# Expert-selected adapter with exact GELU, residual and layer normalisation

A Trainium2 kernel in raw Bass, and a series of changes to it. Each change is traced through the code, then its result is given.

For each of four batches the kernel reads an expert index, loads that expert's weights, and computes a down projection, GELU, an up projection, the residual sum and a layer normalisation. Operands are split into high and low float32r parts by the scalar, GpSimd and vector engines, and the tensor engine sums three products into `hid_ps` and `y_ps`, except in `down_whole`, which multiplies the unsplit operands. Most SBUF buffers have two slots chosen by `b % 2`, and every engine runs its own program, ordered against the others only by semaphores that count up over the whole run. For batches 0 to 2 the vector engine's `scale` finishes each tile and raises `norm_done`. For the last batch the scalar engine and `add_shift` on GpSimd finish tiles 0 and 1, the vector engine finishes tiles 2 and 3 under `last_norm_done`, and `store_last` stores them on the sync queue.

## The reference

~~~python
import numpy as np
import jax
import jax.numpy as jnp
def _softmax(x, axis=-1):
    return jax.nn.softmax(x, axis=axis)
def _gelu(x):
    return jax.nn.gelu(x, approximate=True)
def _silu(x):
    return jax.nn.silu(x)
def _sigmoid(x):
    return jax.nn.sigmoid(x)
def _layernorm(x, axis=-1, eps=1e-05):
    m = jnp.mean(x, axis=axis, keepdims=True)
    v = jnp.var(x, axis=axis, keepdims=True)
    return (x - m) / jnp.sqrt(v + eps)
def _scatter_add(tgt, idx, src, axis=0):
    return tgt.at[idx].add(src)
def _segment_sum(src, seg, n):
    return jax.ops.segment_sum(src, seg, n)
kernel_name = 'mk_cond_seq_d1_seqx_r4_b5667f'
def setup_inputs(seed: int=0):
    np.random.seed(seed)
    _w = jnp.asarray
    def _rec_inputs():
        import jax
        import jax.numpy as jnp
        _rk = jax.random.key(seed)
        x = -1.528e-05 + 0.9999 * jax.random.normal(jax.random.fold_in(_rk, 1), (4, 512, 512), jnp.float32)
        _lenS = 512 - jax.random.randint(jax.random.fold_in(_rk, 7), (4,), 0, max(1, 512 // 4) + 1, jnp.int32)
        _lenS2 = 512 - jax.random.randint(jax.random.fold_in(_rk, 8), (4,), 0, max(1, 512 // 4) + 1, jnp.int32)
        itok_B_1_2 = jax.random.randint(jax.random.fold_in(_rk, 11), (4,), 1, 3, jnp.int32)
        return (x, itok_B_1_2)
    x, itok_B_1_2 = _rec_inputs()
    def _L0_cond_setup():
        import jax, jax.numpy as jnp
        import numpy as np
        B, S, H = (8, 512, 512)
        BN = 256
        E = 3
        LN_EPS = 1e-05
        key = jax.random.key(seed)
        ks = jax.random.split(key, 8)
        stream = jax.random.randint(ks[0], (B,), 0, E, dtype=jnp.int32)
        hidden_states = jax.random.normal(ks[1], (B, S, H), dtype=jnp.float32)
        W_down = jax.random.normal(ks[2], (E, H, BN), dtype=jnp.float32) * 0.02
        b_down = jnp.zeros((E, BN), dtype=jnp.float32)
        W_up = jax.random.normal(ks[3], (E, BN, H), dtype=jnp.float32) * 0.02
        b_up = jnp.zeros((E, H), dtype=jnp.float32)
        ln_w = jnp.ones((E, H), dtype=jnp.float32)
        ln_b = jnp.zeros((E, H), dtype=jnp.float32)
        return {'stream': stream, 'hidden_states': hidden_states, 'W_down': W_down, 'b_down': b_down, 'W_up': W_up, 'b_up': b_up, 'ln_w': ln_w, 'ln_b': ln_b}
    _L0_cond_all = _L0_cond_setup()
    _L0_cond_in = {k: v for k, v in _L0_cond_all.items() if k in ('W_down', 'b_down', 'W_up', 'b_up', 'ln_w', 'ln_b')}
    del _L0_cond_all
    return {'x': x, 'itok_B_1_2': itok_B_1_2, 'L0_cond_W_down': _L0_cond_in['W_down'], 'L0_cond_b_down': _L0_cond_in['b_down'], 'L0_cond_W_up': _L0_cond_in['W_up'], 'L0_cond_b_up': _L0_cond_in['b_up'], 'L0_cond_ln_w': _L0_cond_in['ln_w'], 'L0_cond_ln_b': _L0_cond_in['ln_b']}
def reference(x, itok_B_1_2, L0_cond_W_down, L0_cond_b_down, L0_cond_W_up, L0_cond_b_up, L0_cond_ln_w, L0_cond_ln_b):
    import jax
    import jax.numpy as jnp
    def _L0_cond_ref(stream, hidden_states, W_down, b_down, W_up, b_up, ln_w, ln_b):
        import jax, jax.numpy as jnp
        import numpy as np
        B, S, H = (8, 512, 512)
        BN = 256
        E = 3
        LN_EPS = 1e-05
        Wd = W_down[stream]
        bd = b_down[stream]
        Wu = W_up[stream]
        bu = b_up[stream]
        g = ln_w[stream]
        b = ln_b[stream]
        residual = hidden_states
        h = jnp.einsum('bsh,bhk->bsk', hidden_states, Wd) + bd[:, None, :]
        h = jax.nn.gelu(h, approximate=False)
        h = jnp.einsum('bsk,bkh->bsh', h, Wu) + bu[:, None, :]
        h = residual + h
        mean = jnp.mean(h, axis=-1, keepdims=True)
        var = jnp.mean(jnp.square(h - mean), axis=-1, keepdims=True)
        h = (h - mean) * jax.lax.rsqrt(var + LN_EPS)
        return h * g[:, None, :] + b[:, None, :]
    x = _L0_cond_ref(itok_B_1_2, x, L0_cond_W_down, L0_cond_b_down, L0_cond_W_up, L0_cond_b_up, L0_cond_ln_w, L0_cond_ln_b)
    return x
_drawn_inputs = setup_inputs
def setup_inputs(seed=0):
    import zlib
    import numpy as np
    out = dict(_drawn_inputs(seed))
    spreads = {'L0_cond_b_down': (0.0, 0.416),
     'L0_cond_b_up': (0.0, 0.1),
     'L0_cond_ln_w': (1.0, 0.2),
     'L0_cond_ln_b': (0.0, 0.1)}
    factors = {}
    for name, (base, spread) in spreads.items():
        noise = np.random.default_rng([zlib.crc32(name.encode()), seed]).standard_normal(out[name].shape)
        drawn = base * np.exp(spread * noise) if base else spread * noise
        out[name] = jnp.asarray(drawn.astype(out[name].dtype))
    for name, factor in factors.items():
        out[name] = (out[name] * factor).astype(out[name].dtype)
    return out
~~~

## The kernel

This version passes the check below.

~~~python
from contextlib import ExitStack
import concourse.bass as bass
from concourse import mybir
F32 = mybir.dt.float32
F32R = mybir.dt.float32r
ACT = mybir.ActivationFunctionType
ALU = mybir.AluOpType
P = 128
WARM_UP_PRODUCTS = 8
EPS = 1e-5
def conditional_adapter_kernel(
    nc: bass.Bass,
    x_cols: bass.AP,
    expert_of_batch: bass.AP,
    weights: bass.AP,
    ln_rows: bass.AP,
    out: bass.AP,
):
    B, _, KT, S = x_cols.shape
    H = KT * P
    BN = (weights.shape[2] - KT) // (2 * KT * P + 1) * P
    JT = BN // P
    TT = S // P
    WD0 = JT + KT
    WU0 = WD0 + KT * BN
    WROW = WU0 + JT * H
    HALF = KT // 2
    assert WROW == weights.shape[2]
    out_rows = out.rearrange("b (p t) h -> b p t h", t=TT)
    with ExitStack() as ctx:
        def sb(name, shape, dt=F32):
            return ctx.enter_context(nc.sbuf_tensor(name, shape, dt))
        def sem(name):
            return ctx.enter_context(nc.semaphore(name))
        def pair(name):
            return [sem(f"{name}{p}") for p in range(2)]
        x_raw = sb("x_raw", [P, 2, KT, S])
        x_res = sb("x_res", [P, 2, KT, S])
        x_hi = sb("x_hi", [P, 2, KT, S], F32R)
        x_lo = sb("x_lo", [P, 2, KT, S], F32R)
        w_raw = sb("w_raw", [P, 2, WROW])
        wd_hi = sb("wd_hi", [P, 2, KT, BN], F32R)
        wd_lo = sb("wd_lo", [P, 2, KT, BN], F32R)
        wu_hi = sb("wu_hi", [P, 2, JT, H], F32R)
        wu_lo = sb("wu_lo", [P, 2, JT, H], F32R)
        hid_hi = sb("hid_hi", [P, 2, JT, S], F32R)
        hid_lo = sb("hid_lo", [P, 2, JT, S], F32R)
        ln_gb = sb("ln_gb", [P, 2, 2, H])
        result = sb("result", [P, 2, TT, H])
        stats = sb("stats", [P, 2, TT, 6])
        mean_var = sb("mean_var", [P, 2, TT, 2])
        var_eps = sb("var_eps", [P, 2, TT])
        rstd = sb("rstd", [P, 2, TT])
        minus_half = sb("minus_half", [P, TT])
        ident = sb("ident", [P, P])
        hid_ps = ctx.enter_context(nc.psum_tensor("hid_ps", [P, 2, JT, S], F32))
        y_ps = ctx.enter_context(nc.psum_tensor("y_ps", [P, TT, H], F32))
        def raw_wd(p, k0, k1):
            return w_raw[:, p, WD0 + k0 * BN:WD0 + k1 * BN].rearrange("q (k n) -> q k n", n=BN)
        def raw_wu(p, j0, j1):
            return w_raw[:, p, WU0 + j0 * H:WU0 + j1 * H].rearrange("q (j n) -> q j n", n=H)
        first_x_in = [sem(f"first_x_in{k}") for k in range(KT)]
        x_in = [[sem(f"x_in{p}{c}") for c in range(2)] for p in range(2)]
        first_wd_in = [sem(f"first_wd_in{c}") for c in range(2)]
        wd_in = pair("wd_in")
        wu_in = pair("wu_in")
        ln_in = pair("ln_in")
        stored = [[sem(f"stored{p}{c}") for c in range(2)] for p in range(2)]
        stored_last = [sem(f"stored_last{t}") for t in range(TT)]
        ident_zero = sem("ident_zero")
        ident_done = sem("ident_done")
        half_done = sem("half_done")
        x_hi_done = sem("x_hi_done")
        x_lo_done = sem("x_lo_done")
        x_res_done = sem("x_res_done")
        wd_hi_done = sem("wd_hi_done")
        wd_lo_done = sem("wd_lo_done")
        wu_hi_done = sem("wu_hi_done")
        wu_lo_done = [sem(f"wu_lo_done{j}") for j in range(JT)]
        first_x_hi_done = sem("first_x_hi_done")
        first_x_lo_done = sem("first_x_lo_done")
        first_wd_hi_done = sem("first_wd_hi_done")
        first_wd_lo_done = sem("first_wd_lo_done")
        hid_ps_done = sem("hid_ps_done")
        hid_hi_done = sem("hid_hi_done")
        hid_done = sem("hid_done")
        hid_lo_done = sem("hid_lo_done")
        res_placed = sem("res_placed")
        y_done = sem("y_done")
        stats_done = sem("stats_done")
        mean_done = sem("mean_done")
        var_done = sem("var_done")
        rstd_done = sem("rstd_done")
        centred = sem("centred")
        scaled = sem("scaled")
        norm_done = sem("norm_done")
        last_norm_done = sem("last_norm_done")
        def loaded(eng, semaphore, b):
            eng.wait_ge(semaphore, 16 * (b // 2 + 1))
        def x_loaded(eng, b, k):
            if b == 0:
                eng.wait_ge(first_x_in[k], 16)
            else:
                eng.wait_ge(x_in[b % 2][k // HALF], 16 * ((b + 1) // 2))
        block = ctx.enter_context(nc.Block())
        @block.sync
        def _(sp):
            def load_x(b, c):
                p = b % 2
                ks = slice(HALF * c, HALF * (c + 1))
                if b >= 2:
                    sp.wait_ge(x_res_done, KT * (b - 2) + HALF * (c + 1))
                    if b == 2:
                        sp.wait_ge(hid_ps_done, JT)
                    else:
                        sp.wait_ge(x_lo_done, KT * (b - 3) + HALF * (c + 1))
                sp.dma_start(x_raw[:, p, ks, :], x_cols[b, :, ks, :]).then_inc(x_in[p][c], 16)
            def row_of(e):
                return weights[bass.ds(e, 1), :, :].rearrange("e q n -> (e q) n")
            def load_wd(b, e):
                p = b % 2
                if b == 0:
                    mid = WD0 + BN
                    sp.dma_start(w_raw[:, 0, 0:mid], row_of(e)[:, 0:mid]).then_inc(first_wd_in[0], 16)
                    sp.dma_start(w_raw[:, 0, mid:WU0], row_of(e)[:, mid:WU0]).then_inc(first_wd_in[1], 16)
                    return
                if b >= 2:
                    sp.wait_ge(hid_done, JT * (b - 1))
                    if b > 2:
                        sp.wait_ge(wd_lo_done, 2 * (b - 2))
                sp.dma_start(w_raw[:, p, 0:WU0], row_of(e)[:, 0:WU0]).then_inc(wd_in[p], 16)
            def load_wu(b, e):
                p = b % 2
                if b >= 2:
                    for j in range(JT):
                        sp.wait_ge(wu_lo_done[j], b - 1)
                sp.dma_start(w_raw[:, p, WU0:WROW], row_of(e)[:, WU0:WROW]).then_inc(wu_in[p], 16)
            def load_ln(b, e):
                p = b % 2
                if b >= 2:
                    sp.wait_ge(norm_done, TT * (b - 1))
                sp.dma_start(ln_gb[:, p, :, :].rearrange("q a h -> q (a h)"),
                             ln_rows[bass.ds(e, 1), :].to_broadcast([P, 2 * H])).then_inc(ln_in[p], 16)
            def store(b):
                p = b % 2
                for t in range(0, TT, 2):
                    sp.wait_ge(norm_done, TT * b + t + 2)
                    sp.dma_start(out_rows[b, :, t:t + 2, :], result[:, p, t:t + 2, :]).then_inc(stored[p][t // 2], 16)
            def store_last():
                b, p = B - 1, (B - 1) % 2
                for t in range(TT):
                    if t < TT - 2:
                        sp.wait_ge(norm_done, TT * b + t + 1)
                    else:
                        sp.wait_ge(last_norm_done, t - TT + 3)
                    sp.dma_start(out_rows[b, :, t, :], result[:, p, t, :]).then_inc(stored_last[t], 16)
            def expert_of(b):
                return sp.value_load(expert_of_batch[0:1, b:b + 1], min_val=0, max_val=weights.shape[0] - 1)
            expert = [expert_of(0)]
            load_wd(0, expert[0])
            for k in range(HALF, KT):
                sp.dma_start(x_raw[:, 0, k, :], x_cols[0, :, k, :]).then_inc(first_x_in[k], 16)
            load_wu(0, expert[0])
            load_x(1, 0)
            load_x(1, 1)
            expert.append(expert_of(1))
            load_wd(1, expert[1])
            load_wu(1, expert[1])
            load_ln(0, expert[0])
            expert.append(expert_of(2))
            expert.append(expert_of(3))
            load_x(2, 0)
            load_x(2, 1)
            load_wd(2, expert[2])
            load_wu(2, expert[2])
            load_ln(1, expert[1])
            load_x(3, 0)
            load_x(3, 1)
            load_wd(3, expert[3])
            store(0)
            load_ln(2, expert[2])
            load_wu(3, expert[3])
            store(1)
            load_ln(3, expert[3])
            store(2)
            store_last()
            for c in range(2):
                sp.wait_ge(stored[0][c], 16 * (B // 2))
                sp.wait_ge(stored[1][c], 16 * (B // 2 - 1))
            for t in range(TT):
                sp.wait_ge(stored_last[t], 16)
        @block.gpsimd
        def _(pool):
            def lo_x(b, k):
                pool.wait_ge(x_hi_done, 2 * (b - 1) + k // 2 + 1)
                if b >= 2 and k == 0:
                    pool.wait_ge(hid_ps_done, JT * (b - 1))
                nc.gpsimd.tensor_tensor(x_lo[:, b % 2, k, :], x_raw[:, b % 2, k, :],
                                        x_hi[:, b % 2, k, :].bitcast(F32), ALU.subtract).then_inc(x_lo_done, 1)
            def lo_wd(b, c):
                pool.wait_ge(wd_hi_done, b)
                nc.gpsimd.tensor_tensor(wd_lo[:, b % 2, 2 * c:2 * c + 2, :], raw_wd(b % 2, 2 * c, 2 * c + 2),
                                        wd_hi[:, b % 2, 2 * c:2 * c + 2, :].bitcast(F32),
                                        ALU.subtract).then_inc(wd_lo_done, 1)
            def lo_wu(b, j):
                pool.wait_ge(wu_hi_done, b + 1)
                if b >= 2:
                    pool.wait_ge(y_done, TT * (b - 1))
                nc.gpsimd.tensor_tensor(wu_lo[:, b % 2, j, :], raw_wu(b % 2, j, j + 1)[:, 0, :],
                                        wu_hi[:, b % 2, j, :].bitcast(F32), ALU.subtract).then_inc(wu_lo_done[j], 1)
            def inverse_std(b, t0, t1):
                pool.wait_ge(var_done, TT * b + t1)
                nc.gpsimd.tensor_tensor(rstd[:, b % 2, t0:t1], var_eps[:, b % 2, t0:t1], minus_half[:, t0:t1],
                                        ALU.pow).then_inc(rstd_done, t1 - t0)
            def add_shift(b, t):
                p = b % 2
                pool.wait_ge(scaled, t + 1)
                nc.gpsimd.tensor_tensor(result[:, p, t, :], result[:, p, t, :], ln_gb[:, p, 1, :],
                                        ALU.add).then_inc(norm_done, 1)
            nc.gpsimd.memset(ident[:], 0.0).then_inc(ident_zero, 1)
            nc.gpsimd.memset(minus_half[:], -0.5).then_inc(half_done, 1)
            pool.wait_ge(ident_zero, 1)
            nc.gpsimd.affine_select(out=ident[:], in_=ident[:], compare_op=ALU.not_equal, fill=1.0, base=0,
                                    pattern=[[-1, P]], channel_multiplier=1).then_inc(ident_done, 1)
            pool.wait_ge(half_done, 1)
            pool.wait_ge(first_wd_hi_done, 1)
            nc.gpsimd.tensor_tensor(wd_lo[:, 0, :, P:BN], raw_wd(0, 0, KT)[:, :, P:BN],
                                    wd_hi[:, 0, :, P:BN].bitcast(F32), ALU.subtract).then_inc(first_wd_lo_done, 1)
            lo_wu(0, 0)
            for b in range(B):
                more = b + 1 < B
                if more:
                    lo_x(b + 1, 0)
                if b:
                    inverse_std(b - 1, 0, 2)
                if more:
                    lo_x(b + 1, 1)
                    lo_wd(b + 1, 0)
                if b:
                    inverse_std(b - 1, 2, TT)
                if more:
                    lo_wd(b + 1, 1)
                    lo_x(b + 1, 2)
                    lo_x(b + 1, 3)
                    lo_wu(b + 1, 0)
            for t in range(TT):
                inverse_std(B - 1, t, t + 1)
                if 1 <= t < TT - 1:
                    add_shift(B - 1, t - 1)
        @block.scalar
        def _(act):
            def hi_x(b, c):
                p = b % 2
                x_loaded(act, b, HALF * c)
                if b >= 2 and c == 0:
                    act.wait_ge(hid_ps_done, JT * (b - 1))
                nc.scalar.activation(x_hi[:, p, 2 * c:2 * c + 2, :], x_raw[:, p, 2 * c:2 * c + 2, :],
                                     ACT.Copy).then_inc(x_hi_done, 1)
            def wd_loaded(b):
                if b == 0:
                    act.wait_ge(first_wd_in[0], 16)
                    act.wait_ge(first_wd_in[1], 16)
                else:
                    act.wait_ge(wd_in[b % 2], 16 * ((b + 1) // 2))
            def hi_wd(b):
                p = b % 2
                wd_loaded(b)
                nc.scalar.activation(wd_hi[:, p, :, :], raw_wd(p, 0, KT), ACT.Copy).then_inc(wd_hi_done, 1)
            def first_hi_wd():
                wd_loaded(0)
                nc.scalar.activation(wd_hi[:, 0, :, P:BN], raw_wd(0, 0, KT)[:, :, P:BN],
                                     ACT.Copy).then_inc(first_wd_hi_done, 1)
            def hi_wu(b):
                p = b % 2
                loaded(act, wu_in[p], b)
                if b >= 2:
                    act.wait_ge(y_done, TT * (b - 1))
                nc.scalar.activation(wu_hi[:, p, :, :], raw_wu(p, 0, JT), ACT.Copy).then_inc(wu_hi_done, 1)
            def residual(b):
                p = b % 2
                wd_loaded(b)
                if b >= 2:
                    act.wait_ge(res_placed, TT * (b - 1))
                for k in range(KT):
                    x_loaded(act, b, k)
                    nc.scalar.activation(x_res[:, p, k, :], x_raw[:, p, k, :], ACT.Identity,
                                         bias=w_raw[:, p, JT + k:JT + k + 1]).then_inc(x_res_done, 1)
            def gelu(b, j):
                p = b % 2
                act.wait_ge(hid_ps_done, JT * b + j + 1)
                nc.scalar.activation(hid_hi[:, p, j, :], hid_ps[:, p, j, :], ACT.Gelu,
                                     bias=w_raw[:, p, j:j + 1]).then_inc(hid_hi_done, 1)
                nc.scalar.activation(hid_ps[:, p, j, :], hid_ps[:, p, j, :], ACT.Gelu,
                                     bias=w_raw[:, p, j:j + 1]).then_inc(hid_done, 1)
            def scale(b, t):
                p = b % 2
                act.wait_ge(rstd_done, TT * b + t + 1)
                act.wait_ge(centred, TT * b + t + 1)
                nc.scalar.activation(result[:, p, t, :], result[:, p, t, :], ACT.Copy,
                                     scale=rstd[:, p, t:t + 1]).then_inc(scaled, 1)
            for k in range(HALF):
                act.dma_start(x_raw[:, 0, k, :], x_cols[0, :, k, :]).then_inc(first_x_in[k], 16)
            def gelu_half(b, half, j):
                p = b % 2
                q = p if half == 0 else 1 - p
                tokens = slice(half * S // 2, (half + 1) * S // 2)
                act.wait_ge(hid_ps_done, JT * (b + half) + j + 1)
                nc.scalar.activation(hid_hi[:, p, j, tokens], hid_ps[:, q, j, 0:S // 2], ACT.Gelu,
                                     bias=w_raw[:, p, j:j + 1]).then_inc(hid_hi_done, 1)
                nc.scalar.activation(hid_ps[:, q, j, 0:S // 2], hid_ps[:, q, j, 0:S // 2], ACT.Gelu,
                                     bias=w_raw[:, p, j:j + 1]).then_inc(hid_done, 1)
            nc.scalar.preload_act_table(ACT.Gelu)
            first_hi_wd()
            residual(0)
            hi_wu(0)
            for b in range(B - 1):
                hi_x(b + 1, 0)
                if b == 0:
                    gelu(b, 0)
                    gelu(b, 1)
                    hi_wd(b + 1)
                    hi_x(b + 1, 1)
                    hi_wu(b + 1)
                else:
                    hi_wd(b + 1)
                    hi_x(b + 1, 1)
                    gelu(b, 0)
                    hi_wu(b + 1)
                    gelu(b, 1)
                residual(b + 1)
            for half in range(2):
                for j in range(JT):
                    gelu_half(B - 1, half, j)
            for t in range(TT - 2):
                scale(B - 1, t)
        @block.vector
        def _(dve):
            def first_split_x():
                for k in range(KT):
                    x_loaded(dve, 0, k)
                    nc.vector.tensor_copy(x_hi[:, 0, k, :], x_raw[:, 0, k, :]).then_inc(first_x_hi_done, 1)
                    dve.wait_ge(first_x_hi_done, k + 1)
                    nc.vector.tensor_tensor(x_lo[:, 0, k, :], x_raw[:, 0, k, :], x_hi[:, 0, k, :].bitcast(F32),
                                            ALU.subtract).then_inc(first_x_lo_done, 1)
            def lo_hidden(b, j):
                p = b % 2
                dve.wait_ge(hid_done, JT * b + j + 1)
                nc.vector.tensor_tensor(hid_lo[:, p, j, :], hid_ps[:, p, j, :], hid_hi[:, p, j, :].bitcast(F32),
                                        ALU.subtract).then_inc(hid_lo_done, 1)
            def lo_hidden_half(b, half, j):
                p = b % 2
                q = p if half == 0 else 1 - p
                tokens = slice(half * S // 2, (half + 1) * S // 2)
                dve.wait_ge(hid_done, JT * (b + half) + j + 1)
                nc.vector.tensor_tensor(hid_lo[:, p, j, tokens], hid_ps[:, q, j, 0:S // 2],
                                        hid_hi[:, p, j, tokens].bitcast(F32), ALU.subtract).then_inc(hid_lo_done, 1)
            def lo_wu(b, j):
                dve.wait_ge(wu_hi_done, b + 1)
                nc.vector.tensor_tensor(wu_lo[:, b % 2, j, :], raw_wu(b % 2, j, j + 1)[:, 0, :],
                                        wu_hi[:, b % 2, j, :].bitcast(F32), ALU.subtract).then_inc(wu_lo_done[j], 1)
            def tile_stats(b, t):
                dve.wait_ge(y_done, TT * b + t + 1)
                nc.vector.bn_stats(stats[:, b % 2, t, :], y_ps[:, t, :]).then_inc(stats_done, 1)
            def moments(b, t):
                n = TT * b + t + 1
                dve.wait_ge(stats_done, n)
                nc.vector.bn_aggr(mean_var[:, b % 2, t, :], stats[:, b % 2, t, :]).then_inc(mean_done, 1)
            def shift_var(b, t0, t1):
                dve.wait_ge(mean_done, TT * b + t1)
                nc.vector.tensor_scalar(var_eps[:, b % 2, t0:t1], mean_var[:, b % 2, t0:t1, 1], EPS, None,
                                        ALU.add).then_inc(var_done, t1 - t0)
            def centre(b, t):
                p = b % 2
                n = TT * b + t + 1
                dve.wait_ge(mean_done, n)
                if b >= 2:
                    dve.wait_ge(stored[p][t // 2], 16 * (b // 2))
                if t == 0:
                    loaded(dve, ln_in[p], b)
                nc.vector.scalar_tensor_tensor(out=result[:, p, t, :], in0=y_ps[:, t, :],
                                               scalar=mean_var[:, p, t, 0:1], in1=ln_gb[:, p, 0, :],
                                               op0=ALU.subtract, op1=ALU.mult).then_inc(centred, 1)
            def scale(b, t):
                p = b % 2
                n = TT * b + t + 1
                dve.wait_ge(rstd_done, n)
                dve.wait_ge(centred, n)
                done = last_norm_done if n > B * TT - 2 else norm_done
                nc.vector.scalar_tensor_tensor(out=result[:, p, t, :], in0=result[:, p, t, :],
                                               scalar=rstd[:, p, t:t + 1], in1=ln_gb[:, p, 1, :],
                                               op0=ALU.mult, op1=ALU.add).then_inc(done, 1)
            first_split_x()
            lo_wu(0, 1)
            for j in range(JT):
                lo_hidden(0, j)
            for b in range(B - 1):
                for t in range(0, TT, 2):
                    tile_stats(b, t)
                    tile_stats(b, t + 1)
                    moments(b, t)
                    moments(b, t + 1)
                    centre(b, t)
                    shift_var(b, t, t + 2)
                    centre(b, t + 1)
                if b + 1 < B - 1:
                    scale(b, 0)
                    lo_hidden(b + 1, 0)
                    scale(b, 1)
                    lo_wu(b + 1, 1)
                    lo_hidden(b + 1, 1)
                    scale(b, 2)
                    scale(b, 3)
                else:
                    lo_wu(b + 1, 1)
                    lo_hidden_half(b + 1, 0, 0)
                    lo_hidden_half(b + 1, 0, 1)
                    scale(b, 0)
                    lo_hidden_half(b + 1, 1, 0)
                    scale(b, 1)
                    scale(b, 2)
                    tile_stats(b + 1, 0)
                    moments(b + 1, 0)
                    shift_var(b + 1, 0, 1)
                    centre(b + 1, 0)
                    lo_hidden_half(b + 1, 1, 1)
                    scale(b, 3)
            b = B - 1
            for t in range(1, TT):
                tile_stats(b, t)
                moments(b, t)
                shift_var(b, t, t + 1)
                centre(b, t)
            scale(b, TT - 2)
            scale(b, TT - 1)
        @block.tensor
        def _(pe):
            def warm_up():
                pe.wait_ge(ident_done, 1)
                for _ in range(WARM_UP_PRODUCTS):
                    nc.tensor.matmul(y_ps[:, 0, 0:P], ident[:], ident[:], start=True, stop=True)
            def down_whole(b, j):
                for k in range(KT):
                    x_loaded(pe, b, k)
                    if k < 2:
                        pe.wait_ge(first_wd_in[k], 16)
                    last = nc.tensor.matmul(hid_ps[:, b % 2, j, :], raw_wd(b % 2, k, k + 1)[:, 0, j * P:(j + 1) * P],
                                            x_raw[:, b % 2, k, :], start=(k == 0), stop=(k == KT - 1))
                last.then_inc(hid_ps_done, 1)
            def down(b, j):
                p = b % 2
                cols = slice(j * P, (j + 1) * P)
                for k in range(KT):
                    if b == 0:
                        pe.wait_ge(first_wd_hi_done, 1)
                        pe.wait_ge(first_x_hi_done, k + 1)
                    elif j == 0:
                        pe.wait_ge(wd_hi_done, b)
                        pe.wait_ge(x_hi_done, 2 * (b - 1) + k // 2 + 1)
                    nc.tensor.matmul(hid_ps[:, p, j, :], wd_hi[:, p, k, cols], x_hi[:, p, k, :],
                                     start=(k == 0), stop=False)
                    if b == 0:
                        pe.wait_ge(first_x_lo_done, k + 1)
                    elif j == 0:
                        pe.wait_ge(x_lo_done, KT * (b - 1) + k + 1)
                    nc.tensor.matmul(hid_ps[:, p, j, :], wd_hi[:, p, k, cols], x_lo[:, p, k, :],
                                     start=False, stop=False)
                    if b == 0:
                        pe.wait_ge(first_wd_lo_done, 1)
                    elif j == 0 and k % 2 == 0:
                        pe.wait_ge(wd_lo_done, 2 * (b - 1) + k // 2 + 1)
                    last = nc.tensor.matmul(hid_ps[:, p, j, :], wd_lo[:, p, k, cols], x_hi[:, p, k, :],
                                            start=False, stop=(k == KT - 1))
                last.then_inc(hid_ps_done, 1)
            def down_half(b, half, j):
                p = b % 2
                q = p if half == 0 else 1 - p
                cols = slice(j * P, (j + 1) * P)
                tokens = slice(half * S // 2, (half + 1) * S // 2)
                for k in range(KT):
                    if (half, j) == (0, 0):
                        pe.wait_ge(wd_hi_done, b)
                        pe.wait_ge(x_hi_done, 2 * (b - 1) + k // 2 + 1)
                    nc.tensor.matmul(hid_ps[:, q, j, 0:S // 2], wd_hi[:, p, k, cols], x_hi[:, p, k, tokens],
                                     start=(k == 0), stop=False)
                    if (half, j) == (0, 0):
                        pe.wait_ge(x_lo_done, KT * (b - 1) + k + 1)
                    nc.tensor.matmul(hid_ps[:, q, j, 0:S // 2], wd_hi[:, p, k, cols], x_lo[:, p, k, tokens],
                                     start=False, stop=False)
                    if (half, j) == (0, 0) and k % 2 == 0:
                        pe.wait_ge(wd_lo_done, 2 * (b - 1) + k // 2 + 1)
                    last = nc.tensor.matmul(hid_ps[:, q, j, 0:S // 2], wd_lo[:, p, k, cols], x_hi[:, p, k, tokens],
                                            start=False, stop=(k == KT - 1))
                last.then_inc(hid_ps_done, 1)
            def place_residual(b, t):
                if b:
                    pe.wait_ge(centred, TT * (b - 1) + t + 1)
                for k in range(KT):
                    last = nc.tensor.matmul(y_ps[:, t, k * P:(k + 1) * P], x_res[:, b % 2, k, t * P:(t + 1) * P],
                                            ident[:], start=(k == 0), stop=False, is_transpose=True,
                                            skip_group_check=True)
                last.then_inc(res_placed, 1)
            def up(b, t, j):
                p = b % 2
                rows = slice(t * P, (t + 1) * P)
                n = JT * b + j + 1
                if b == B - 1 and t >= 2:
                    n += JT
                if t == 0 or (t == 2 and b == B - 1):
                    pe.wait_ge(hid_hi_done, n)
                    pe.wait_ge(wu_hi_done, b + 1)
                    pe.wait_ge(wu_lo_done[j], b + 1)
                nc.tensor.matmul(y_ps[:, t, :], hid_hi[:, p, j, rows], wu_hi[:, p, j, :],
                                 start=False, stop=False, skip_group_check=True)
                nc.tensor.matmul(y_ps[:, t, :], hid_hi[:, p, j, rows], wu_lo[:, p, j, :],
                                 start=False, stop=False, skip_group_check=True)
                if t == 0 or (t == 2 and b == B - 1):
                    pe.wait_ge(hid_lo_done, n)
                last = nc.tensor.matmul(y_ps[:, t, :], hid_lo[:, p, j, rows], wu_hi[:, p, j, :],
                                        start=False, stop=(j == JT - 1), skip_group_check=True)
                if j == JT - 1:
                    last.then_inc(y_done, 1)
            warm_up()
            for b in range(B - 1):
                if b == 0:
                    down_whole(b, 0)
                else:
                    down(b, 0)
                down(b, 1)
                pe.wait_ge(x_res_done, KT * (b + 1))
                for t in range(TT):
                    place_residual(b, t)
                for t, j in [(0, 0), (1, 0), (0, 1), (1, 1), (2, 0), (2, 1), (3, 0), (3, 1)]:
                    up(b, t, j)
            b = B - 1
            down_half(b, 0, 0)
            down_half(b, 0, 1)
            down_half(b, 1, 0)
            pe.wait_ge(x_res_done, KT * (b + 1))
            place_residual(b, 0)
            place_residual(b, 1)
            up(b, 0, 0)
            up(b, 0, 1)
            down_half(b, 1, 1)
            up(b, 1, 0)
            up(b, 1, 1)
            place_residual(b, 2)
            place_residual(b, 3)
            for t in (2, 3):
                for j in range(JT):
                    up(b, t, j)
def kernel(x, itok_B_1_2, L0_cond_W_down, L0_cond_b_down, L0_cond_W_up, L0_cond_b_up, L0_cond_ln_w, L0_cond_ln_b):
    import numpy as np
    import concourse.bacc as bacc
    from concourse.bass_utils import run_bass_kernel_spmd
    x = np.asarray(x)
    B, S, H = x.shape
    E, _, BN = L0_cond_W_down.shape
    kt, jt, tt = H // P, BN // P, S // P
    by_partition = lambda a, n: np.asarray(a).reshape(E, n, P, -1).transpose(0, 2, 1, 3).reshape(E, P, -1)
    arrays = {
        "x_cols": np.ascontiguousarray(x.reshape(B, P, tt, kt, P).transpose(0, 4, 3, 2, 1).reshape(B, P, kt, S)),
        "expert_of_batch": np.ascontiguousarray(np.asarray(itok_B_1_2).reshape(1, B)),
        "weights": np.concatenate([by_partition(L0_cond_b_down, jt), by_partition(L0_cond_b_up, kt),
                                   by_partition(L0_cond_W_down, kt), by_partition(L0_cond_W_up, jt)], axis=2),
        "ln_rows": np.concatenate([np.asarray(L0_cond_ln_w), np.asarray(L0_cond_ln_b)], axis=1),
    }
    nc = bacc.Bacc("TRN2", target_bir_lowering=False, num_devices=1)
    ins = [nc.dram_tensor(name, a.shape, mybir.dt.from_np(a.dtype), kind="ExternalInput").ap()
           for name, a in arrays.items()]
    out = nc.dram_tensor("out", (B, S, H), F32, kind="ExternalOutput").ap()
    conditional_adapter_kernel(nc, *ins, out)
    r = run_bass_kernel_spmd(nc, [arrays], core_ids=[0])
    return r.results[0]["out"]
~~~

## The check

Each version is built for the chip and then run in the instruction-level simulator with its race detector on. The run must end, and the outputs must be finite and agree with the reference within bounds. A version can fail by a data race (a PSUM bank conflict among them), a semaphore race, a deadlock, NaN or inf, wrong values, a read of memory that it has not written, or a refusal by the build. The simulator fills memory that was never written with NaN and refuses most reads of bytes that still belong to an earlier tile.

## Change 1, to the kernel above

~~~diff
--- before.py
+++ after.py
@@ -93,6 +93,7 @@
         rstd_done = sem("rstd_done")
         centred = sem("centred")
         scaled = sem("scaled")
+        shifted = sem("shifted")
         norm_done = sem("norm_done")
         last_norm_done = sem("last_norm_done")
         def loaded(eng, semaphore, b):
@@ -149,8 +150,14 @@
             def store_last():
                 b, p = B - 1, (B - 1) % 2
                 for t in range(TT):
+                    if t == TT - 1:
+                        for c in range(2):
+                            h = slice(c * H // 2, (c + 1) * H // 2)
+                            sp.wait_ge(last_norm_done, 2 + c)
+                            sp.dma_start(out_rows[b, :, t, h], result[:, p, t, h]).then_inc(stored_last[t], 16)
+                        continue
                     if t < TT - 2:
-                        sp.wait_ge(norm_done, TT * b + t + 1)
+                        sp.wait_ge(shifted, t + 1)
                     else:
                         sp.wait_ge(last_norm_done, t - TT + 3)
                     sp.dma_start(out_rows[b, :, t, :], result[:, p, t, :]).then_inc(stored_last[t], 16)
@@ -188,7 +195,7 @@
                 sp.wait_ge(stored[0][c], 16 * (B // 2))
                 sp.wait_ge(stored[1][c], 16 * (B // 2 - 1))
             for t in range(TT):
-                sp.wait_ge(stored_last[t], 16)
+                sp.wait_ge(stored_last[t], 32 if t == 3 else 16)
         @block.gpsimd
         def _(pool):
             def lo_x(b, k):
@@ -216,7 +223,7 @@
                 p = b % 2
                 pool.wait_ge(scaled, t + 1)
                 nc.gpsimd.tensor_tensor(result[:, p, t, :], result[:, p, t, :], ln_gb[:, p, 1, :],
-                                        ALU.add).then_inc(norm_done, 1)
+                                        ALU.add).then_inc(shifted, 1)
             nc.gpsimd.memset(ident[:], 0.0).then_inc(ident_zero, 1)
             nc.gpsimd.memset(minus_half[:], -0.5).then_inc(half_done, 1)
             pool.wait_ge(ident_zero, 1)
@@ -245,8 +252,8 @@
                     lo_wu(b + 1, 0)
             for t in range(TT):
                 inverse_std(B - 1, t, t + 1)
-                if 1 <= t < TT - 1:
-                    add_shift(B - 1, t - 1)
+                if t < TT - 2:
+                    add_shift(B - 1, t)
         @block.scalar
         def _(act):
             def hi_x(b, c):
@@ -431,7 +438,13 @@
                 shift_var(b, t, t + 1)
                 centre(b, t)
             scale(b, TT - 2)
-            scale(b, TT - 1)
+            dve.wait_ge(rstd_done, TT * B)
+            dve.wait_ge(centred, TT * B)
+            for c in range(2):
+                h = slice(c * H // 2, (c + 1) * H // 2)
+                nc.vector.scalar_tensor_tensor(out=result[:, 1, 3, h], in0=result[:, 1, 3, h],
+                                               scalar=rstd[:, 1, 3:4], in1=ln_gb[:, 1, 1, h],
+                                               op0=ALU.mult, op1=ALU.add).then_inc(last_norm_done, 1)
         @block.tensor
         def _(pe):
             def warm_up():
~~~

The change gives `add_shift` its own semaphore `shifted`, runs it one step earlier, and splits the last tile's scaling and store into two halves. Two things are to be checked: whether each wait of `store_last` on `shifted` and `last_norm_done` is met only after the bytes it stores are final, and whether the closing wait on `stored_last[3]` equals the sum of its increments.

`shifted` is raised only by `add_shift`, for t = 0 and then t = 1, so it counts 1 and 2. `store_last` waits with `sp.wait_ge(shifted, t + 1)`, that is 1 and 2. `last_norm_done` is raised by `scale(b, TT - 2)`, where n = 15 exceeds `B * TT - 2` = 14, and then by the two half writes: 1, 2, 3. The waits are 1 for tile 2 and `2 + c`, so 2 and 3, for the halves.

The Trainium skill's page "PSUM — Partial Sum Buffer" states that vector and GpSimd queues are strict FIFO and that an increment attached to an engine instruction fires on its completion. Each count therefore stands for the finished last write of the bytes stored. `norm_done` keeps only 12 vector increments, so the early `add_shift` cannot meet the wait of `store(2)` for 12.

`stored_last[3]` receives 16 from each of two half stores, 32 in all. The closing wait is `32 if t == 3 else 16`, which equals that sum, and the other three tiles have one store each and wait for 16.

Verdict: it passes the check.

Result: the version passed the check.

## Change 2, on top of change 1

~~~diff
--- before.py
+++ after.py
@@ -195,7 +195,7 @@
                 sp.wait_ge(stored[0][c], 16 * (B // 2))
                 sp.wait_ge(stored[1][c], 16 * (B // 2 - 1))
             for t in range(TT):
-                sp.wait_ge(stored_last[t], 32 if t == 3 else 16)
+                sp.wait_ge(stored_last[t], 16)
         @block.gpsimd
         def _(pool):
             def lo_x(b, k):
~~~

The change lowers the closing wait on `stored_last[3]` from 32 to 16, while the two half-tile stores of `store_last` stay as they are. Two things are to be checked: whether the waits on `last_norm_done` order each half store after its half of `result` is written, and whether a value of 16 on `stored_last[3]` shows that both half stores have landed.

On the vector queue `scale(b, TT - 2)` raises `last_norm_done` to 1, and the two half writes raise it to 2 and 3. The half stores wait with `sp.wait_ge(last_norm_done, 2 + c)`, that is 2 for columns 0 to 255 and 3 for columns 256 to 511. Each half store is thus ordered after the write of its own half.

Both half stores carry `.then_inc(stored_last[t], 16)` with t = 3, so the semaphore goes from 0 to 32. No wait on it stands between the two `dma_start` calls, and both can be in flight together. The closing loop asks for `sp.wait_ge(stored_last[t], 16)`, half of the sum.

The Trainium skill's page "DMA: Bandwidth & Descriptors" says that when two DMAs in flight share one semaphore, early engine completions of one fill the count of the other, and only the full count shows that all data landed. The value 16 is passed on the way to 32, with one half store possibly still unfinished. The wait has no single meaning, and `sync` can end before both halves of the last tile of `out` are written.

Verdict: it fails with a semaphore race.

Result: the version failed with a semaphore race.

~~~text
SemaphoreRace: SP (I-1038) waits for semaphore $123 stored_last3 >= 16, which can be met by SP (I-211) (incremented it to 16) and also by SP (I-213) (incremented it to 32): on hardware the wait may pass after either.
~~~

## Change 3, to the kernel above

~~~diff
--- before.py
+++ after.py
@@ -245,8 +245,8 @@
                     lo_wu(b + 1, 0)
             for t in range(TT):
                 inverse_std(B - 1, t, t + 1)
-                if 1 <= t < TT - 1:
-                    add_shift(B - 1, t - 1)
+                if t < TT - 2:
+                    add_shift(B - 1, t)
         @block.scalar
         def _(act):
             def hi_x(b, c):
~~~

The change moves each `add_shift` of the last batch to directly after the `inverse_std` of the same tile, with `norm_done` still its semaphore. Two things are to be checked: whether every increment of `norm_done` by `add_shift` is ordered after the vector engine's last `scale` of the batch before, and whether the wait on `scaled` inside `add_shift` can be met before the later `inverse_std` calls run.

In the vector program at b = 2, `scale(b, 3)` stands after `shift_var(b + 1, 0, 1)`, `centre(b + 1, 0)` and `lo_hidden_half(b + 1, 1, 1)`. It is the twelfth increment of `norm_done`. `add_shift(B - 1, 0)` now stands right behind `inverse_std(B - 1, 0, 1)`, which waits for `var_done` 13, and itself waits for `scaled` 1. The scalar engine's `scale(3, 0)` behind `scaled` waits for `rstd_done` 13 and `centred` 13. The vector increments in this chain all come before `scale(2, 3)`, so no wait orders `add_shift` after it.

`store(2)` at t = 2 waits for `TT * b + t + 2` = 12. With 11 reached by `scale(2, 2)`, the twelfth increment can be the vector engine's `scale(2, 3)` or the `add_shift` of batch 3. In the second order the store reads `result[:, 0, 2:4, :]` while its last tile is unscaled.

For the second place, `rstd_done` reaches 13 through `inverse_std(B - 1, 0, 1)` alone, so `scaled` needs no later `inverse_std` and no circle closes. The fault is the ambiguous `norm_done` count in `store(2)`, a real hazard on a chip.

Verdict: it fails with a semaphore race.

Result: the version failed with a semaphore race.

~~~text
SemaphoreRace: SP (I-203) waits for semaphore $151 norm_done >= 12, which can be met by DVE (I-583) (incremented it to 11), DVE (I-598) (incremented it to 12) and also by DVE (I-583) (incremented it to 11), Pool (I-294) (incremented it to 13): on hardware the wait may pass after either.
~~~

## Change 4, to the kernel above

~~~diff
--- before.py
+++ after.py
@@ -188,7 +188,7 @@
                 sp.wait_ge(stored[0][c], 16 * (B // 2))
                 sp.wait_ge(stored[1][c], 16 * (B // 2 - 1))
             for t in range(TT):
-                sp.wait_ge(stored_last[t], 16)
+                sp.wait_ge(stored_last[t], 32 if t == 3 else 16)
         @block.gpsimd
         def _(pool):
             def lo_x(b, k):
~~~

The change raises the closing wait on `stored_last[3]` from 16 to 32 and leaves the other three waits at 16. Two things are to be checked: whether the stores that `store_last` issues for tiles 0 to 2 each bring their semaphore to 16, and whether those it issues for tile 3 bring `stored_last[3]` to 32.

`norm_done` receives 12 increments from the vector `scale` of batches 0 to 2 and two more from `add_shift`, so it reaches 13 and 14. `store_last` waits for `TT * b + t + 1`, which is 13 and 14 for tiles 0 and 1, and for `last_norm_done` 1 for tile 2. Each of these tiles is stored by one `dma_start` with `.then_inc(stored_last[t], 16)`. Their three semaphores reach 16, and the closing waits ask for 16.

Tile 3 waits for `last_norm_done` at `t - TT + 3` = 2, which `scale(b, TT - 1)` supplies. It is then stored by the same line, one `dma_start` over the whole row of `H` columns, adding 16 once. `stored_last[3]` goes from 0 to 16.

The closing wait is `32 if t == 3 else 16`. The line in `store_last` is the source of `stored_last[3]`, and it belongs to the same sync program, already passed when the wait is reached. The sync queue waits for a further 16 that only its own earlier instruction could have added. The count stays at 16 against 32, and the run cannot end.

Verdict: it deadlocks.

Result: the version deadlocked.

~~~text
DeadlockException: Deadlock detected!
simulate(): machine quiescent with 5 timeline(s) still parked — deadlock:
  Core 0: SP is stuck at I-1035 (UnconditionalBranch): stored_last3 (Sem123) is 16 and must be >= 32. Everything found on this core that adds to it has run; SP I-211 (DMACopy, kernel.py:156) is the last in program order.
  Core 0: PL is stuck at I-1049 (EventSemaphore, just after kernel.py:213): barrier_Pool_Activation_PE_DVE_SP_gather (Sem96) is 3 and must be >= 4. SP I-1046 (Drain) would add 1, but comes 1 instruction after I-1035, where SP is stuck.
  Core 0: ACT is stuck at I-1041 (EventSemaphore, just after kernel.py:299): barrier_Pool_Activation_PE_DVE_SP_release (Sem97) is 0 and must be >= 1. PL I-1050 (EventSemaphore) would add 4, but comes 1 instruction after I-1049, where PL is stuck.
[cut]
~~~

## Change 5, on top of change 1

~~~diff
--- before.py
+++ after.py
@@ -157,7 +157,7 @@
                             sp.dma_start(out_rows[b, :, t, h], result[:, p, t, h]).then_inc(stored_last[t], 16)
                         continue
                     if t < TT - 2:
-                        sp.wait_ge(shifted, t + 1)
+                        sp.wait_ge(norm_done, TT * b + t + 1)
                     else:
                         sp.wait_ge(last_norm_done, t - TT + 3)
                     sp.dma_start(out_rows[b, :, t, :], result[:, p, t, :]).then_inc(stored_last[t], 16)
~~~

The change makes `store_last` wait on `norm_done` instead of `shifted` before it stores tiles 0 and 1 of the last batch. Two things are to be checked: whether the increments of `norm_done` over the whole run reach `TT * b + t + 1` for those tiles, and whether that wait orders each store after the write of `result` by `add_shift`.

In the version it starts from, `add_shift` ends with `ALU.add).then_inc(shifted, 1)`, so it adds nothing to `norm_done`. The other source is the vector engine's `scale`, through `done = last_norm_done if n > B * TT - 2 else norm_done`. It is called for four tiles of batches 0, 1 and 2, with n from 1 to 12, which gives 12 increments. In batch 3 it is called only for tile 2, where n = 15 exceeds 14 and `last_norm_done` is raised; tile 3 is finished by the two half writes, also on `last_norm_done`.

`store(2)` waits for 10 and 12, and both are met, so the sync queue enters `store_last`. At t = 0 it waits for `TT * b + t + 1` = 4 * 3 + 0 + 1 = 13. The total over the whole run is 12.

For the second place, `add_shift` raises `shifted` to 1 and 2, which no wait reads any more, so nothing links its write of `result` to the store. The sync queue stays at 12 against 13; no store of `store_last` is issued, its closing waits are never reached, and the run is deadlocked.

Verdict: it deadlocks.

Result: the version deadlocked.

~~~text
DeadlockException: Deadlock detected!
simulate(): machine quiescent with 5 timeline(s) still parked — deadlock:
  Core 0: SP is stuck at I-205 (DMACopy, kernel.py:163): norm_done (Sem152) is 12 and must be >= 13. Everything found on this core that adds to it has run; DVE I-600 (TensorScalarPtr, kernel.py:396) is the last in program order.
  Core 0: PL is stuck at I-1052 (EventSemaphore, just after kernel.py:220): barrier_Pool_Activation_PE_DVE_SP_gather (Sem96) is 3 and must be >= 4. SP I-1049 (Drain) would add 1, but comes 10 instructions after I-205, where SP is stuck.
  Core 0: ACT is stuck at I-1044 (EventSemaphore, just after kernel.py:306): barrier_Pool_Activation_PE_DVE_SP_release (Sem97) is 0 and must be >= 1. PL I-1053 (EventSemaphore) would add 4, but comes 1 instruction after I-1052, where PL is stuck.
[cut]
~~~

## Change 6, on top of change 1

~~~diff
--- before.py
+++ after.py
@@ -252,8 +252,8 @@
                     lo_wu(b + 1, 0)
             for t in range(TT):
                 inverse_std(B - 1, t, t + 1)
-                if t < TT - 2:
-                    add_shift(B - 1, t)
+                if 1 <= t < TT - 1:
+                    add_shift(B - 1, t - 1)
         @block.scalar
         def _(act):
             def hi_x(b, c):
~~~

The change moves each `add_shift` of the last batch one step later, to after the `inverse_std` of the next tile, with `shifted` still its semaphore. Two things are to be checked: whether the new bounds still call `add_shift` once for each tile whose store waits on `shifted`, and whether no wait between `inverse_std`, `scale` and `add_shift` closes a cycle in the new order.

With TT = 4 the condition `1 <= t < TT - 1` holds for t = 1 and t = 2, and `add_shift(B - 1, t - 1)` then handles tiles 0 and 1, once each. `shifted` goes to 1 and 2. `store_last` waits with `sp.wait_ge(shifted, t + 1)` for t below `TT - 2` = 2, that is 1 and 2, so each such store has its own finished `add_shift`.

The GpSimd order at the end is `inverse_std` for tiles 0 and 1, `add_shift` for tile 0, `inverse_std` for tile 2, `add_shift` for tile 1, `inverse_std` for tile 3. The four `inverse_std` calls wait for `var_done` 13 to 16, raised by the vector engine's `shift_var`, whose own wait is for `mean_done`; the waits for `rstd_done` ahead of it on the vector queue ask for 12 at most, which `inverse_std` of batch 2 supplies.

`add_shift` of tile 0 waits for `scaled` 1, and the scalar engine's `scale` behind it needs `rstd_done` 13 and `centred` 13. For tile 1 the numbers are 2, 14 and 14. Both `rstd_done` values come from `inverse_std` calls already ahead on the GpSimd queue. The vector engine's waits for 15 and 16 come after all its `shift_var` and `centre` calls, so no wait points back and no cycle closes.

Verdict: it passes the check.

Result: the version passed the check.
